# A change to a kernel

A Trainium2 kernel in raw Bass. Each change is traced through the code before it is run; then its result is given, and at the end why.

## The inputs

The reference program's inputs, by name, type and shape:

~~~text
L0_attn_hidden_states: float32 [1, 1024, 256]
L0_attn_Wq: float32 [256, 256]
L0_attn_Wk: float32 [256, 64]
L0_attn_Wv: float32 [256, 64]
L0_attn_Wo: float32 [256, 256]
L0_ffn_gate_w: float32 [60, 256]
L0_ffn_shared_gate_w: float32 [1, 256]
L0_ffn_w13: float32 [60, 352, 256]
L0_ffn_w2: float32 [60, 256, 176]
L0_ffn_se_gate_up_w: float32 [1408, 256]
L0_ffn_se_down_w: float32 [256, 704]
L0_c: float32 [1, 256]
L0_wmod: float32 [256, 1536]
~~~

## The kernel

This version passes the check below. Parts that the changes do not touch are left out, as marked.

~~~python
import concourse.bass as bass
from concourse import mybir
from contextlib import ExitStack
def adaln_layer(nc, x_in, cos_in, sin_in, c_in, wmod_in, wqkv_in, wo_in, wr_in, segu_in, sedn_in,
                w13_in, w2_in, xdisp, ychoice, out):
    f32, bf16, i32, u32 = mybir.dt.float32, mybir.dt.bfloat16, mybir.dt.int32, mybir.dt.uint32
    ALU, ACT, AX = mybir.AluOpType, mybir.ActivationFunctionType, mybir.AxisListType
    S, D = x_in.shape
    P = 128
    NT, NC = S // P, D // P
    HD, NH, NG = 16, 16, 4
    HP = 32
    Q_PARTS, K_PARTS = "hhhmml", "hmlhmh"
    SR = 6 * HD
    SM = SR + 2
    QKV = (NH + 2 * NG) * HD
# ... lines 17 to 24 left out
    MAXOV = (S * TOPK) // P - 1
    EPS = 1e-5
# ... lines 27 to 49 stand in the diff
    N_EMPTY = BUFS + 1
    ctx = ExitStack()
    with ctx:
        def sb(name, shape, dt=f32):
            return ctx.enter_context(nc.sbuf_tensor(name, shape, dt))
# ... lines 55 to 58 left out
        x = sb("x", [P, NT, D])
        xh = sb("xh", [P, NT, RW])
        hT = sb("hT", [P, NC, S])
        qkv = sb("qkv", [P, NT, QKV])
# ... lines 63 to 74 stand in the diff
        wide = sb("wide", [P, NC * 6 * D])
        wqkv = sb("wqkv", [P, NC, QKV])
        wo = sb("wo", [P, NC, D])
        wr = sb("wr", [P, NC, NE + 1])
        segu = sb("segu", [P, NC, 2 * ISH])
# ... lines 80 to 85 stand in the diff
        upper = sb("upper", [P, P], bf16)
        onesb = sb("onesb", [P, P], bf16)
# ... lines 88 to 90 left out
        stats = sb("stats", [P, NT, 6])
        mv = sb("mv", [P, NT, 2])
# ... lines 93 to 99 stand in the diff
        place_i = sb("place_i", [P, TOPK, NT], u32)
        spare_i = sb("spare_i", [P, BUFS], u32)
# ... lines 102 to 111 left out
        KS = SC[:, :].bitcast(bf16)[:, 0:NT * NG * (SM + 2)].rearrange("p (t g c) -> p t g c", t=NT, g=NG)
        crep = SC[:, 1600:1600 + NC * P].rearrange("p (c n) -> p c n", c=NC)
        rt = xh[:, :, :].rearrange("p t n -> p (t n)")[:, 0:16 * (NH + NG) * 4].rearrange("p (k t n) -> p k t n", k=4, t=4)
# ... lines 115 to 122 left out
        wog = wide[:, 0:NC * D].rearrange("p (c n) -> p c n", c=NC)
        AT = qkv[:, :, :].rearrange("p t n -> p (t n)")[:, 0:NT * D].rearrange("p (t n) -> p t n", t=NT)
        QTf = QT[:, :, :].rearrange("p h s -> p (h s)").bitcast(f32)
        SH = QTf[:, 0:NT * D].rearrange("p (t n) -> p t n", t=NT)
# ... lines 127 to 130 left out
        XC = [xh, rows3(QSf[:, 0:NT * RW]), rows3(QSf[:, NT * RW:2 * NT * RW]),
              rows3(qkv[:, :, :].rearrange("p t n -> p (t n)")[:, 0:NT * RW])]
        at = [0]
        def carve(rows, width, n):
            at[0] += width * n
            return [QSf[0:rows, at[0] - width * (n - b):at[0] - width * (n - b) + width] for b in range(n)]
        XG, YS, XGT = carve(P, RW, BUFS), carve(P, D, BUFS), carve(P, D, 2)
        SL, HS, HST = carve(P, I, 2), carve(P, I, 2), carve(IC, 2 * P, 2)
        wmod = wide[:, :].rearrange("p (c n) -> p c n", c=NC)
# ... lines 140 to 146 stand in the diff
        EP = [ps(f"EP{p}", [P, 2, 512]) for p in range(2)]
        M2 = ps("M2", [P, 2, 512])
        PV = ps("PV", [P, 512])
        M3 = ps("M3", [P, 512])
        BANK = [EP[0][:, 0], EP[0][:, 1], EP[1][:, 0], EP[1][:, 1], M2[:, 0], M2[:, 1], PV[:, :], M3[:, :]]
        MR = [BANK[4], BANK[5], BANK[7]]
        ld_x, ld_c, ld_rope, ld_mod = [sem("ld_x0"), sem("ld_x1")], sem("ld_c"), sem("ld_rope"), [sem("ld_mod0"), sem("ld_mod1")]
        ld_qkv, ld_wo, ld_wr, ld_sh = sem("ld_qkv"), sem("ld_wo"), sem("ld_wr"), sem("ld_sh")
        ld_w = [sem(f"ld_w{r}") for r in range(RING // 2)]
# ... lines 156 to 159 left out
        s_var, s_h, s_tr, s_trev = (sem(n) for n in ("s_var", "s_h", "s_tr", "s_trev"))
        s_qkv, s_qkvev, s_rope, s_split, s_qs, s_qa = (sem(n) for n in ("s_qkv", "s_qkvev", "s_rope", "s_split", "s_qs", "s_qa"))
        s_qk, s_qkd, s_qkA, s_qkD = (sem(n) for n in ("s_qk", "s_qkd", "s_qkA", "s_qkD"))
        m_fill, m_free, a_free, s_negm = sem("m_fill"), sem("m_free"), sem("a_free"), sem("s_negm")
        e_fill, e_done, pv_step = sem("e_fill"), sem("e_done"), sem("pv_step")
        s_at, s_atev, s_wog, s_ao, s_x1 = (sem(n) for n in ("s_at", "s_atev", "s_wog", "s_ao", "s_x1"))
# ... lines 166 to 169 left out
        m_xt, m_xtev, m_gu, m_silu, m_h, m_ht, m_htev, m_y, m_yev = (sem(f"m_{n}") for n in ("xt", "xtev", "gu", "silu", "h", "ht", "htev", "y", "yev"))
        o_ld = sem("o_ld")
# ... lines 172 to 183 stand in the diff
            return QS[:, tt1, :, HD * Q_PARTS.index(c):HD * Q_PARTS.index(c) + HD]
        def qk_evac(item, bank):
            h, is_k, j = item
            rows = SM if is_k else SR
            return ((KT if is_k else QT)[0:rows, j:j + 2, 512 * h:512 * h + 512],
                    bank[0:rows, :].bitcast(bf16).rearrange("p (j s) -> p j s", j=2))
        @block.sync
        def _(sp):
            wm = wmod_in.rearrange("(c p) n -> p c n", p=P)
            for h in range(2):
                sp.dma_start(x[:, 4 * h:4 * h + 4, :],
                             x_in[512 * h:512 * h + 512, :].rearrange("(t p) d -> p t d", p=P)).then_inc(ld_x[h], 16)
                if h == 0:
                    sp.dma_start(ccol[:, 0, :], c_in).then_inc(ld_c, 16)
                    sp.dma_start(wmod[:, :, 0:2 * D], wm[:, :, 0:2 * D]).then_inc(ld_mod[0], 16)
# ... lines 199 to 201 left out
            sp.dma_start(wmod[:, :, 2 * D:6 * D], wm[:, :, 2 * D:6 * D]).then_inc(ld_mod[1], 16)
# ... lines 203 to 206 left out
                         sedn_in[0:(NSC - 1) * P, :].rearrange("(c p) n -> p c n", p=P)).then_inc(ld_sh, 16)
            sp.dma_start(sedn[0:SLAST, NSC - 1, :], sedn_in[(NSC - 1) * P:ISH, :]).then_inc(ld_sh, 16)
# ... lines 209 to 222 stand in the diff
                if weights and k % 2 == 0:
                    sp.wait_ge(m_y, e - 2)
                    load_pair(e + 6, (k + 6) % RING)
# ... lines 226 to 229 left out
            def overflow_weights(b, done):
                x = sp.value_load(ovei[0:1, bass.ds(b, 1)], min_val=0, max_val=NE - 1)
                sp.dma_start(w13[:, 0, :], w13_in[bass.ds(x, 1), :, :].rearrange("e p n -> p (e n)")).then_inc(done, 16)
                sp.dma_start(w2[:, 0, :], w2_in[bass.ds(x, 1), :, :].rearrange("e p n -> p (e n)")).then_inc(done, 16)
# ... lines 234 to 236 left out
            for k in range(RING):
# ... lines 238 to 242 left out
            for e in range(NE - RING, NE + 1 - BUFS):
                if e == NE - 6:
                    sp.wait_ge(m_y, NE - RING + 1)
# ... lines 246 to 268 left out
        def _(pool):
# ... lines 270 to 280 left out
            pool.memset(KS[:, :, :, SR:SM], 1.0).then_inc(s_pad, 1)
            pool.wait_ge(s_ident, 2)
            pool.tensor_copy(identb[:, :], ident[:, :]).then_inc(s_ident, 1)
            pool.memset(VA[:, :, :, :], 0.0).then_inc(s_pad, 1)
            pool.wait_ge(s_pad, 2)
            pool.memset(VA[:, :, :, HD:HD + 1], 1.0).then_inc(s_pad, 1)
            pool.wait_ge(s_pad, 3)
            for h in range(2):
                tt = slice(4 * h, 4 * h + 4)
                pool.wait_ge(s_qkvev, 4 * h + 4)
                pool.tensor_copy(VA[:, tt, :, 0:HD],
                                 qkv[:, tt, (NH + NG) * HD:].rearrange("p t (g d) -> p t g d", g=NG)).then_inc(s_va, 1)
            pool.wait_ge(s_qs, 1)
            pool.tensor_tensor(q1, q1, q1_part("h"), ALU.subtract).then_inc(s_qs, 1)
            pool.wait_ge(s_qs, 3)
            pool.tensor_tensor(q1_part("l"), q1, q1_part("m"), ALU.subtract).then_inc(s_qs, 1)
# ... lines 297 to 303 stand in the diff
            pool.tensor_copy(empty[:, :, D].bitcast(u32), spare_i[:, :]).then_inc(empty_ok, 1)
            pool.affine_select(out=upper[:, :], in_=onesb[:, :], compare_op=ALU.is_gt, fill=0.0,
# ... lines 306 to 309 left out
            for h in range(2):
                tt = slice(4 * h, 4 * h + 4)
                pool.wait_ge(s_var2, h + 1)
                pool.tensor_tensor(rstd[:, tt], veps[:, tt], mhalf[:, 0:4], ALU.pow).then_inc(s_rstd, 1)
                pool.wait_ge(s_tr2, 2 * h + 2)
# ... lines 315 to 321 stand in the diff
            pool.wait_ge(s_placed, TOPK)
            pool.wait_ge(s_xc, 2)
            pool.wait_ge(s_slot, 1)
            pool.wait_ge(s_xm, 4)
            for t in range(NT):
                if t == 2:
                    pool.wait_ge(s_slot, 2)
                for k in range(TOPK):
                    i = t * TOPK + k
                    pool.indirect_dma_start(out=xdisp, out_offset=bass.IndirectOffsetOnAxis(ap=sloti[:, i:i + 1], axis=0),
                                            in_=XC[k][:, t, :], in_offset=None).then_inc(s_disp, 16)
            pool.wait_ge(s_sh, EARLY)
            pool.tensor_tensor(x[:, 0:EARLY, :], x[:, 0:EARLY, :], SH[:, 0:EARLY, :], ALU.add).then_inc(s_base, 1)
            def send(e, b, ld, n, sent):
                pool.wait_ge(ld, n)
                if sent is not None:
                    pool.wait_ge(y_st[b], sent)
                pool.tensor_tensor(yplace[:, b:b + 1], XG[b][:, D:RW].bitcast(u32), zero[:, 0:1], ALU.add).then_inc(m_place, 1)
# ... lines 340 to 364 left out
        def _(act):
# ... lines 366 to 374 left out
            def rows_T1(tp):
                act.wait_ge(s_tr, tp + 1)
                modulated(hT, BANK[3 + tp], tp, 0).then_inc(s_trev, 1)
            rows_T1(0)
            rows_T1(1)
            for t in range(NT):
# ... lines 381 to 384 left out
                nc.scalar.activation(qkv[:, t, :], BANK[(7 + t) % 8][:, 0:QKV], ACT.Copy).then_inc(s_qkvev, 1)
            def q_copies(h):
                tt = slice(4 * h, 4 * h + 4)
                for i in (1, 2, 4):
                    o = HD * Q_PARTS.index(Q_PARTS[i])
                    ins = nc.scalar.activation(QS[:, tt, :, HD * i:HD * i + HD], QS[:, tt, :, o:o + HD], ACT.Copy)
                ins.then_inc(s_qa, 1)
            act.wait_ge(s_split, 1)
            q_copies(0)
            act.wait_ge(s_mod, 2)
            for b in range(2):
                nc.scalar.activation(MOD[:, 2 + 2 * b:4 + 2 * b, :], BANK[4 + b].rearrange("p (b n) -> p b n", b=2), ACT.Copy).then_inc(s_modev, 1)
            nc.scalar.activation(modc[:, 3:5, :], BANK[3][:, 2 * NC:4 * NC].rearrange("p (k c) -> p k c", k=2), ACT.Copy).then_inc(s_modev, 1)
            for n, item in enumerate(QK):
# ... lines 399 to 425 stand in the diff
                modulated(h2T, BANK[H2_BANK[tp]], tp, 3).then_inc(s_tr2ev, 1)
            def row_copies(h):
                act.wait_ge(s_xm, 2 * h + 2)
                tt = slice(4 * h, 4 * h + 4)
                for k in range(1, TOPK):
                    ins = nc.scalar.activation(XC[k][:, tt, 0:D], xh[:, tt, 0:D], ACT.Copy)
                ins.then_inc(s_xc, 1)
            def router_exp(h):
                act.wait_ge(s_ld, h + 1)
# ... lines 435 to 466 stand in the diff
            rows_T2(2)
            rows_T2(3)
            router_exp(1)
            nc.scalar.activation(sgate[:, 0, :], sgate[:, 1, :], ACT.Exp, scale=-1.0).then_inc(s_pe, 1)
            def shared_evac(t):
# ... lines 472 to 474 left out
                nc.scalar.activation(shT[:, 0:4, :], BANK[4].rearrange("p (c n) -> p c n", c=4), ACT.Copy)
                nc.scalar.activation(shT[:, 4, :], BANK[5][:, 0:P], ACT.Copy)
                nc.scalar.activation(shT[0:SLAST, 5, :], BANK[5][0:SLAST, P:2 * P], ACT.Copy).then_inc(s_shT, 1)
            def shared_silu(t):
# ... lines 479 to 481 left out
                nc.scalar.activation(shg.rearrange("p (a n) -> p a n", a=2), EP[0][:, :, 0:SHH], ACT.Silu).then_inc(s_silu, 1)
# ... lines 483 to 515 left out
            for t in POOL_TILES:
                act.wait_ge(s_yg[t], 16)
                for k in range(TOPK):
                    nc.scalar.activation(YG[t][:, k, :], YG[t][:, k, :], ACT.Copy, scale=top[:, t, k:k + 1]).then_inc(s_weighted, 1)
        @block.vector
        def _(dve):
            count = [0]
            def then(ins):
                count[0] += 1
                ins.then_inc(dv, 1)
                dve.wait_ge(dv, count[0])
            def statistics(h, var_sem):
# ... lines 528 to 533 left out
                nc.vector.tensor_scalar(veps[:, 4 * h:4 * h + 4], mv[:, 4 * h:4 * h + 4, 1], EPS, None, ALU.add).then_inc(var_sem, 1)
            def normalise(h, done):
                for t in range(4 * h, 4 * h + 4):
                    ins = nc.vector.tensor_scalar(xh[:, t, 0:D], x[:, t, :], mv[:, t, 0:1], rstd[:, t:t + 1], ALU.subtract, ALU.mult)
                ins.then_inc(done, 1)
# ... lines 539 to 549 left out
            for h in range(2):
                dve.wait_ge(s_rstd, h + 1)
                normalise(h, s_h)
                if h == 0:
                    dve.wait_ge(s_mod, 1)
                    nc.vector.tensor_copy(modc[:, 0, :], BANK[0][:, 0:NC])
                    nc.vector.tensor_scalar(modc[:, 1, :], BANK[0][:, NC:2 * NC], 1.0, None, ALU.add).then_inc(s_modc, 1)
            dve.wait_ge(ld_rope, 32)
            dve.wait_ge(s_tr, NT // 2)
            for h in range(2):
                tt = slice(4 * h, 4 * h + 4)
# ... lines 561 to 570 left out
                nc.vector.tensor_tensor(b, R[2], R[3], ALU.add).then_inc(s_rope, 1)
# ... lines 572 to 576 left out
                part = lambda dst, parts, c: dst[:, :, :, HD * parts.index(c):HD * parts.index(c) + HD]
# ... lines 578 to 583 left out
                for src, dst, parts in both:
                    ins = nc.vector.tensor_copy(part(dst, parts, "m"), src)
                then(ins)
                for src, dst, parts in both:
                    ins = nc.vector.tensor_tensor(part(dst, parts, "l"), src, part(dst, parts, "m"), ALU.subtract)
                ins.then_inc(s_split, 1)
                dve.wait_ge(s_split, h + 1)
                for i in range(3, 6):
                    o = HD * K_PARTS.index(K_PARTS[i])
                    ins = nc.vector.tensor_copy(KS[:, tt, :, HD * i:HD * i + HD], KS[:, tt, :, o:o + HD])
                ins.then_inc(s_ks, 1)
            dve.wait_ge(s_qkd, 1)
            dst, src = qk_evac(QK_DVE, BANK[6])
            nc.vector.tensor_copy(dst, src).then_inc(s_qkD, 1)
            ring, taken = [0], [0]
            def take():
                ring[0] += 1
# ... lines 601 to 631 stand in the diff
            for k in (2, 5):
                g0 = gtmp[:, 0, :]
                g1 = gtmp[:, 1, :]
                nc.vector.tensor_scalar(g0, MOD[:, k, :], 0.0, 2.0, ALU.is_ge, ALU.mult)
                then(nc.vector.scalar_tensor_tensor(out=g1, in0=MOD[:, k, :], scalar=-1.0, in1=MOD[:, k, :], op0=ALU.mult, op1=ALU.max))
                then(nc.vector.tensor_scalar(g1, g1, 0.25, None, ALU.max))
# ... lines 638 to 664 stand in the diff
                if t >= 2:
                    dve.wait_ge(s_shtr, t - 1)
                nc.vector.tensor_tensor(shh[t % 2].rearrange("p (a n) -> p a n", a=2), shg.rearrange("p (a n) -> p a n", a=2),
                                        EP[1][:, :, 0:SHH], ALU.mult).then_inc(s_shh, 1)
            def shared_out(t):
                dve.wait_ge(s_dn, t + 1)
                nc.vector.scalar_tensor_tensor(out=SH[:, t, :], in0=BANK[6 + t % 2][:, 0:D], scalar=sgate[:, 0, t:t + 1],
# ... lines 672 to 675 left out
            def router(h):
                tt = slice(4 * h, 4 * h + 4)
                wide4 = lambda v: v[:, tt].unsqueeze(2).to_broadcast([P, 4, NE])
                dve.wait_ge(s_lg, h + 1)
                then(nc.vector.reduce_max(mxl[:, tt], lg[:, tt, 0:NE], AX.X))
                nc.vector.tensor_copy(sgate[:, 1, tt], lg[:, tt, NE])
                nc.vector.tensor_tensor(probs[:, tt, :], lg[:, tt, 0:NE], wide4(mxl), ALU.subtract).then_inc(s_ld, 1)
                dve.wait_ge(s_pe, 2 * h + 1)
                then(nc.vector.reduce_sum(sml[:, tt], probs[:, tt, :], AX.X))
                then(nc.vector.reciprocal(sml[:, tt], sml[:, tt]))
                then(nc.vector.tensor_tensor(probs[:, tt, :], probs[:, tt, :], wide4(sml), ALU.mult))
# ... lines 687 to 694 left out
                then(nc.vector.tensor_copy(topf[:, tt, :], topi[:, tt, :]))
# ... lines 696 to 699 left out
                nc.vector.tensor_reduce(out=mask[:, tt, :], in_=OH[:, tt].rearrange("p t k e -> p t e k"), axis=AX.X, op=ALU.max).then_inc(s_mask, 1)
# ... lines 701 to 707 stand in the diff
            then(nc.vector.tensor_scalar(sgate[:, 1, :], sgate[:, 0, :], 1.0, None, ALU.add))
# ... lines 709 to 720 left out
            then(nc.vector.reduce_sum(nov, gt, AX.X))
            then(nc.vector.tensor_tensor_scan(inc, ones[:, 0:NE], nov, 0.0, ALU.mult, ALU.add))
            then(nc.vector.tensor_tensor(off, inc, nov, ALU.subtract))
# ... lines 724 to 751 left out
            def rows_T(e1, b):
                dve.wait_ge(m_xt, e1)
                nc.vector.tensor_copy(XGT[b], BANK[2 + b][:, 0:D]).then_inc(m_xtev, 1)
# ... lines 755 to 757 left out
            def result(e, k, sent):
# ... lines 759 to 761 left out
                nc.vector.tensor_tensor(YS[k % BUFS], BANK[6 + k % 2][:, 0:D], MOD[:, 5, :], ALU.mult).then_inc(m_yev, 1)
# ... lines 763 to 814 left out
        def _(pe):
            mm, tr = nc.tensor.matmul, nc.tensor.transpose
            I_ = ident[:, :]
            def transpose_tiles(src, bank, tp):
                for t in range(2):
                    for c in range(NC):
                        o = (t * NC + c) * P
                        ins = tr(bank[:, o:o + P], src[:, 2 * tp + t, c * P:(c + 1) * P], I_)
                return ins
# ... lines 824 to 835 left out
            def rows_T1(tp):
                pe.wait_ge(s_h, tp // 2 + 1)
                transpose_tiles(xh, BANK[3 + tp], tp).then_inc(s_tr, 1)
# ... lines 839 to 842 left out
            for t in range(NT):
# ... lines 844 to 846 left out
                pe.wait_ge(s_trev, max(t // 2 + 1, t - 3))
                for c in range(NC):
                    ins = mm(BANK[(7 + t) % 8][:, 0:QKV], hT[:, c, t * P:(t + 1) * P], wqkv[:, c, :], start=c == 0, stop=c == NC - 1)
# ... lines 850 to 852 left out
            for b in range(2):
                for c in range(NC):
                    mm(BANK[4 + b], crep[:, c, :], wmod[:, c, 512 * (1 + b):512 * (2 + b)], start=c == 0, stop=c == NC - 1)
            mod_columns(3, BANK[3]).then_inc(s_mod, 1)
            def transpose_qk(item, bank, done):
                h, is_k, j = item
                b = bank.bitcast(bf16)
                for i in range(2):
                    for t in range(4):
                        src = (KS[:, 4 * h + t, j + i, 0:SM] if is_k else QS[:, 4 * h + t, j + i, :])
# ... lines 863 to 873 stand in the diff
            for n in range(QK_FIRST):
                if n == 1:
                    pe.wait_ge(s_qa, 1)
                if n == 3:
                    pe.wait_ge(s_modev, 3)
                transpose_qk(QK[n], BANK[n], s_qk)
            pe.wait_ge(s_ks, 2)
# ... lines 881 to 984 stand in the diff
                    for c in range(NC):
                        ins = mm(BANK[6][:, t * (NE + 1):(t + 1) * (NE + 1)], h2T[:, c, t * P:(t + 1) * P], wr[:, c, :],
                                 start=c == 0, stop=c == NC - 1)
                return ins
            def shared_half(t, part, a):
                for c in range(NC):
                    o = part * ISH + a * SHH
                    ins = mm(EP[part][:, a, 0:SHH], h2T[:, c, t * P:(t + 1) * P], segu[:, c, o:o + SHH], start=c == 0, stop=c == NC - 1)
                return ins
            def shared_in(t, part, done):
                if t:
                    pe.wait_ge(s_shh if part else s_silu, t)
                shared_half(t, part, 0)
# ... lines 998 to 1004 stand in the diff
            shared_half(0, 0, 0)
            project(2)
            project(3)
# ... lines 1008 to 1015 left out
            def ranks():
                pe.wait_ge(s_mask, 2)
                for t in range(NT):
                    for s in range(t):
                        mm(BANK[7][:, t * NE:(t + 1) * NE], onesb[:, :], mask[:, s, :], start=s == 0, stop=False)
# ... lines 1021 to 1125 left out
def kernel(**inputs):
# ... lines 1127 to 1130 left out
    S, D = a["attn_hidden_states"].shape[1:]
    P, NC = 128, D // 128
    E, I2, _ = a["ffn_w13"].shape
# ... lines 1134 to 1162 left out
~~~

## The check

Each version is built for the chip and then run in the instruction-level simulator with its race detector on. The run must end, and the outputs must be finite and agree with the reference within bounds. A version can fail by a data race, a semaphore race, a deadlock, NaN or inf, wrong values, a read of memory that it has not written, or a refusal by the build. The simulator fills memory that was never written with NaN and refuses most reads of bytes that still belong to an earlier tile. The race detector takes semaphore waits and drains, with what follows from them, as order. Queue order serves between TensorE's matmuls and transposes, except in the row-tile case below; on another engine it does not order a compute instruction's write after an earlier compute instruction's read, whatever the distance. It also counts as data races, when nothing orders them, two engines on one PSUM bank and 32-partition quadrant, reads included; two matmuls from different row tiles of one tiling mode into one bank and quadrant; and two Pool instructions in which different Q7 cores both read or both write the same 16 partitions, the cores being counted from each operand's start partition. A wait on an engine's compute instruction covers its earlier compute instructions. Most reads of SBUF or PSUM bytes last written under another tensor's name are refused, padding included.

## Change 1, to the kernel above

~~~diff
--- before.py
+++ after.py
@@ -27,23 +27,39 @@
     RING = 10
     LAPS = NE // RING
     BUFS = 5
-    U = 2 * NG
-    LEAD = NT + 1
-    STEPS = U * NT
-    Q_FILL, O_FILL = [4 * LEAD + 2], []
-    fills = 4 * LEAD + 2
+    BLOCKS = 2 * NG
+    UNITS = 4 * BLOCKS
+    STEPS = 2 * UNITS
+    LEAD = 4
+    QK = [(0, True, 0), (0, False, 0), (0, False, 2), (0, True, 2), (1, True, 2), (0, False, 4), (0, False, 6)]
+    QK_FIRST = 4
+    QK_DVE = (1, True, 0)
+    QK_STEP = {0: (1, False, 0), 1: (1, False, 2), 6: (1, False, 4), 8: (1, False, 6), 14: (0, False, 8), 16: (0, False, 10),
+               22: (1, False, 8), 24: (1, False, 10), 30: (0, False, 12), 32: (0, False, 14), 38: (1, False, 12), 40: (1, False, 14)}
+    AT_STEP, WO_STEP = STEPS - 5, {STEPS - 4: 0, STEPS - 3: 1}
+    Q_FILL, O_FILL, K_FILL, AT_FILL, WO_FILL = [4 * LEAD + 1], [], {}, [], []
+    fills = 4 * LEAD + 1
     for n in range(STEPS):
         half = 2 * (n + LEAD < STEPS)
         fills += half
         if n % NT == 2 and n > NT:
             fills += 1
             O_FILL.append(fills)
-        if n % NT == NT - 1 and n < STEPS - 1:
-            fills += 2
+        if n % 2 and n < STEPS - 1:
+            fills += 1
             Q_FILL.append(fills)
         fills += half
+        if n in QK_STEP:
+            fills += 1
+            K_FILL[n] = fills
+        if n == AT_STEP:
+            fills += 2
+            AT_FILL += [fills - 1, fills]
+        if n in WO_STEP:
+            fills += 1
+            WO_FILL.append(fills)
     EARLY = NT - 1
-    AT_BANK, WO_BANK, H2_BANK = (4, 5, 5, 7), (7, 4, 4, 5), (5, 7, 7, 4)
+    AT_BANK, WO_BANK, H2_BANK = (None, None, 5, 7), (None, None, 4, 5), (5, 7, 7, 4)
     NB = xdisp.shape[0] // P
     POOL_TILES = (2, 5)
     RW = D + 1
@@ -63,12 +79,11 @@
         QS = sb("QS", [P, NT, NH, SR], bf16)
         QT = sb("QT", [P, NH, S], bf16)
         KT = sb("KT", [P, NG, S], bf16)
-        MS = sb("MS", [P, 2, 4, 4, 2], bf16)
-        negm = sb("negm", [P, 2, 4, 4])
+        MS = sb("MS", [P, 2, 4, 2], bf16)
+        negm = sb("negm", [P, 2, 4])
         SC = sb("SC", [P, 2048])
         VA = sb("VA", [P, NT, NG, HP])
         QSf = QS[:, :, :, :].rearrange("p t h c -> p (t h c)").bitcast(f32)
-        PT = [QSf[:, 2048 * b:2048 * b + 2048].rearrange("p (j q) -> p j q", j=4) for b in range(3)]
         OT = sb("OT", [P, 512])
         MOD = sb("MOD", [P, 6, D])
         modc = sb("modc", [P, 6, NC])
@@ -80,6 +95,8 @@
         sedn = sb("sedn", [P, NSC, D])
         w13 = sb("w13", [P, RING, NC * I13])
         w2 = sb("w2", [IC, RING, 2 * D])
+        ringf = w13[:, :, :].rearrange("p r n -> p (r n)")
+        PT = [ringf[:, 2048 * b:2048 * b + 2048].rearrange("p (i q) -> p i q", i=4) for b in range(3)]
         ident = sb("ident", [P, P])
         identb = sb("identb", [P, P], bf16)
         ones = sb("ones", [P, P])
@@ -93,7 +110,7 @@
         veps = sb("veps", [P, NT])
         mhalf = sb("mhalf", [P, NT])
         rstd = sb("rstd", [P, NT])
-        mx = sb("mx", [P, 2, 4, 4, 2])
+        mx = sb("mx", [P, 2, 4, 2])
         rsum = sb("rsum", [P, 2, 4, 4])
         iota_i = sb("iota_i", [P, NE], i32)
         iotaf = sb("iotaf", [P, NE])
@@ -140,7 +157,6 @@
         shg = wide[:, 0:ISH]
         shh = [wide[:, ISH * (1 + b):ISH * (2 + b)] for b in range(2)]
         shT = wide[:, 3 * ISH:3 * ISH + NSC * P].rearrange("p (c n) -> p c n", c=NSC)
-        ringf = w13[:, :, :].rearrange("p r n -> p (r n)")
         KTf = KT[:, :, :].rearrange("p h s -> p (h s)").bitcast(f32)
         YG = [v[:, TOPK * D * b:TOPK * D * (b + 1)].rearrange("p (k n) -> p k n", k=TOPK)
               for v, b in [(ringf, b) for b in range(NT - 2)] + [(KTf, 0), (KTf, 1)]]
@@ -172,12 +188,11 @@
         s_yg = [sem(f"s_yg{t}") for t in range(NT)]
         s_acc, s_fin, out_st, dv, s_xm, s_base, s_finp, s_weighted, s_raw = sem("s_acc"), sem("s_fin"), sem("out_st"), sem("dv"), sem("s_xm"), sem("s_base"), sem("s_finp"), sem("s_weighted"), sem("s_raw")
         block = ctx.enter_context(nc.Block())
-        def q_unit(n):
-            return divmod(n, 2)
-        QK = [(0, True, 0), (0, False, 0), (0, False, 2), (0, True, 2)] + [(0, False, j) for j in range(4, NH, 2)] + \
-             [(1, False, 0), (1, False, 2), (1, True, 2)] + [(1, False, j) for j in range(4, NH, 2)]
-        QK_FIRST, QK_H1 = 4, 10
-        QK_DVE = (1, True, 0)
+        def q_unit(b):
+            return divmod(b, 2)
+        def unit(u):
+            g, qh = q_unit(u // 4)
+            return g, (4 * qh + u % 4) * P
         tt1 = slice(NT // 2, NT)
         q1 = qkv[:, tt1, 0:NH * HD].rearrange("p t (h d) -> p t h d", d=HD)
         def q1_part(c):
@@ -209,14 +224,15 @@
             def load_pair(e, k):
                 sp.dma_start(w13[:, k:k + 2, :], w13_in[bass.ds(e, 2), :, :].rearrange("e p n -> p e n")).then_inc(ld_w[k // 2], 16)
                 sp.dma_start(w2[:, k:k + 2, :], w2_in[bass.ds(e, 2), :, :].rearrange("e p n -> p e n")).then_inc(ld_w[k // 2], 16)
-            for k in range(0, RING, 2):
-                load_pair(k, k)
             sp.wait_ge(empty_ok, 2)
             full = NB - NB % BUFS
             for b in range(BUFS):
                 sp.dma_start(xdisp[0:full * P, :].rearrange("(a b p) n -> b p a n", b=BUFS, p=P)[b],
                              empty[:, b, :].unsqueeze(1).to_broadcast([P, full // BUFS, RW])).then_inc(empty_st, 16)
             sp.dma_start(xdisp[full * P:, :].rearrange("(b p) n -> p b n", p=P), empty[:, 0:NB - full, :]).then_inc(empty_st, 16)
+            sp.wait_ge(pv_step, STEPS)
+            for k in range(0, RING, 2):
+                load_pair(k, k)
             def load_rows(e, b):
                 sp.dma_start(XG[b], xdisp[bass.ds(e * P, P), :]).then_inc(xg_ld[b], 16)
             def expert(e, k, weights, rows):
@@ -297,7 +313,7 @@
             pool.memset(zero[:, :], 0).then_inc(s_place, 1)
             pool.iota(place_i[:, :, :], pattern=[[1, TOPK], [TOPK * P, NT]], base=0, channel_multiplier=TOPK).then_inc(s_place, 1)
             pool.iota(spare_i[:, :], pattern=[[P, BUFS]], base=S * TOPK, channel_multiplier=1).then_inc(s_place, 1)
-            pool.wait_ge(s_qk, QK_H1 + 3)
+            pool.wait_ge(s_qk, 5)
             pool.wait_ge(s_qkd, 1)
             pool.memset(empty[:, :, 0:D], 0.0).then_inc(empty_ok, 1)
             pool.wait_ge(s_place, 3)
@@ -315,7 +331,7 @@
                 pool.tensor_tensor(xh[:, tt, 0:D], xh[:, tt, 0:D], MOD[:, 4:5, :].to_broadcast([P, 4, D]), ALU.mult).then_inc(s_xm, 1)
                 pool.wait_ge(s_xm, 2 * h + 1)
                 pool.tensor_tensor(xh[:, tt, 0:D], xh[:, tt, 0:D], MOD[:, 3:4, :].to_broadcast([P, 4, D]), ALU.add).then_inc(s_xm, 1)
-            pool.wait_ge(s_at, NT // 2)
+            pool.wait_ge(s_at, 2)
             for k in range(TOPK):
                 pool.tensor_copy(XC[k][:, :, D].bitcast(u32), place_i[:, k, :]).then_inc(s_placed, 1)
             pool.wait_ge(empty_st, 16 * N_EMPTY)
@@ -399,27 +415,21 @@
                 if n == QK_FIRST - 1:
                     act.wait_ge(s_rope, 2)
                     nc.scalar.activation(q1_part("h"), q1, ACT.Copy).then_inc(s_qs, 1)
-                if n == QK_FIRST:
+                if n == QK_FIRST + 1:
                     act.wait_ge(s_qs, 2)
                     nc.scalar.activation(q1_part("m"), q1, ACT.Copy).then_inc(s_qs, 1)
-                if n == QK_H1:
-                    act.wait_ge(s_qs, 4)
-                    q_copies(1)
                 act.wait_ge(s_qk, n + 1)
                 dst, src = qk_evac(item, BANK[n % 4])
                 nc.scalar.activation(dst, src, ACT.Copy).then_inc(s_qkA, 1)
             def take_max(u):
-                g, qh = q_unit(u)
-                for i in range(2):
-                    f = Q_FILL[u] - 1 + i
-                    act.wait_ge(m_fill, f)
-                    src = MR[(f - 1) % 3][SR:SM, :].bitcast(bf16).rearrange("p (j s) -> p j s", j=2)
-                    nc.scalar.activation(QT[SR:SM, 4 * g + 2 * i:4 * g + 2 * i + 2, 512 * qh:512 * qh + 512], src, ACT.Copy).then_inc(a_free, 1)
-            def attention_T(tp):
-                act.wait_ge(s_at, tp + 1)
+                g, q0 = unit(u)
+                act.wait_ge(m_fill, Q_FILL[u])
+                src = MR[(Q_FILL[u] - 1) % 3][SR:SM, 0:2 * P].bitcast(bf16).rearrange("p (j s) -> p j s", j=4)
+                nc.scalar.activation(QT[SR:SM, 4 * g:4 * g + 4, q0:q0 + P], src, ACT.Copy).then_inc(a_free, 1)
+            def attention_T(tp, bank):
                 for c in range(NC):
                     ins = nc.scalar.activation(hT[:, c, 256 * tp:256 * tp + 256].rearrange("p (t n) -> p t n", t=2),
-                                               BANK[AT_BANK[tp]].rearrange("p (t c n) -> p t c n", t=2, c=NC)[:, :, c, :], ACT.Copy)
+                                               bank.rearrange("p (t c n) -> p t c n", t=2, c=NC)[:, :, c, :], ACT.Copy)
                 ins.then_inc(s_trev, 1)
             def rows_T2(tp):
                 act.wait_ge(s_tr2, tp + 1)
@@ -435,32 +445,40 @@
                 tt = slice(4 * h, 4 * h + 4)
                 nc.scalar.activation(probs[:, tt, :], probs[:, tt, :], ACT.Exp).then_inc(s_pe, 1)
             take_max(0)
+            act.wait_ge(s_qs, 4)
+            q_copies(1)
             for n in range(STEPS):
                 for p in range(2):
                     if p == 1 and n % NT == 1 and n > NT:
-                        u = n // NT - 1
-                        act.wait_ge(pv_step, NT * (u + 1))
-                        if u:
-                            act.wait_ge(m_fill, O_FILL[u - 1])
+                        b = n // NT - 1
+                        act.wait_ge(pv_step, NT * (b + 1))
+                        if b:
+                            act.wait_ge(m_fill, O_FILL[b - 1])
                         nc.scalar.activation(OT[:, :], PV[:, :], ACT.Copy).then_inc(s_atev, 1)
-                    if p == 1 and n % NT == NT - 1 and n < STEPS - 1:
-                        take_max(n // NT + 1)
+                    if p == 1 and n % 2 and n < STEPS - 1:
+                        take_max(n // 2 + 1)
                     act.wait_ge(e_fill, 2 * n + p + 1)
                     if n >= 3 and p == 0:
                         act.wait_ge(pv_step, n - 2)
                     nc.scalar.activation(PT[n % 3][:, 2 * p:2 * p + 2, :], EP[p][:, :, :], ACT.Exp, scale=HD ** -0.5).then_inc(e_done, 1)
-                if n == STEPS - 5:
-                    attention_T(0)
-                    attention_T(1)
+                if n in QK_STEP:
+                    act.wait_ge(m_fill, K_FILL[n])
+                    dst, src = qk_evac(QK_STEP[n], MR[(K_FILL[n] - 1) % 3])
+                    nc.scalar.activation(dst, src, ACT.Copy).then_inc(a_free, 1)
+                if n == AT_STEP:
+                    for tp in range(2):
+                        act.wait_ge(m_fill, AT_FILL[tp])
+                        attention_T(tp, MR[(AT_FILL[tp] - 1) % 3])
             act.wait_ge(pv_step, STEPS)
-            act.wait_ge(m_fill, O_FILL[U - 2])
+            act.wait_ge(m_fill, O_FILL[BLOCKS - 2])
             nc.scalar.activation(OT[:, :], PV[:, :], ACT.Copy).then_inc(s_atev, 1)
             act.wait_ge(s_mod1, 1)
             rows_T2(0)
             rows_T2(1)
             router_exp(0)
-            attention_T(2)
-            attention_T(3)
+            for tp in (2, 3):
+                act.wait_ge(s_at, tp - 1)
+                attention_T(tp, BANK[AT_BANK[tp]])
             row_copies(0)
             act.wait_ge(s_gate, 1)
             nc.scalar.activation(shg.rearrange("p (a n) -> p a n", a=2), EP[0][:, :, 0:SHH], ACT.Copy).then_inc(s_raw, 1)
@@ -601,31 +619,49 @@
                 taken[0] += 1
                 dve.wait_ge(m_fill, ring[0])
                 return MR[(ring[0] - 1) % 3]
-            def row_max(k, heads):
-                u, s = divmod(k, NT)
-                for j in heads:
-                    src = take()
-                    nc.vector.reduce_max(mx[:, u % 2, s // 2, j, s % 2:s % 2 + 1], src, AX.X).then_inc(m_free, 1)
-            def minus_max(u):
-                dve.wait_ge(m_free, taken[0])
+            def row_max(k, i):
+                u, s = divmod(k, 2)
+                src = take()
+                nc.vector.reduce_max(mx[:, u % 2, 2 * s + i // 2, i % 2:i % 2 + 1], src, AX.X).then_inc(m_free, 1)
+            def minus_max(u, stage):
                 m, part = negm[:, u % 2], MS[:, u % 2]
-                then(nc.vector.tensor_reduce(out=m, in_=mx[:, u % 2], axis=AX.X, op=ALU.max, negate=True))
-                then(nc.vector.tensor_copy(part[:, :, :, 0], m))
-                nc.vector.tensor_tensor(part[:, :, :, 1], m, part[:, :, :, 0], ALU.subtract).then_inc(s_negm, 1)
+                if stage == 0:
+                    dve.wait_ge(m_free, taken[0])
+                    ins = nc.vector.tensor_reduce(out=m, in_=mx[:, u % 2], axis=AX.X, op=ALU.max, negate=True)
+                else:
+                    dve.wait_ge(dv, count[0])
+                    if stage == 1:
+                        ins = nc.vector.tensor_copy(part[:, :, 0], m)
+                    else:
+                        nc.vector.tensor_tensor(part[:, :, 1], m, part[:, :, 0], ALU.subtract).then_inc(s_negm, 1)
+                        return
+                count[0] += 1
+                ins.then_inc(dv, 1)
+            def first_maxima(k):
+                for i in range(2):
+                    if k % 2 == 0 and 0 < k <= STEPS:
+                        minus_max(k // 2 - 1, i)
+                    if k < STEPS:
+                        row_max(k, i)
+                if k % 2 == 0 and 0 < k <= STEPS:
+                    minus_max(k // 2 - 1, 2)
+            def last_maxima(k):
+                if k < STEPS:
+                    row_max(k, 2)
+                    row_max(k, 3)
             def take_output(u):
                 g, qh = q_unit(u)
                 bank = take()
-                if u == U - 1:
+                if u == BLOCKS - 1:
                     bank = BANK[4]
                 o = bank.rearrange("p (t j c) -> p t j c", t=4, j=4)
                 then(nc.vector.reciprocal(rsum[:, u % 2], o[:, :, :, HD]))
                 nc.vector.tensor_tensor(AT[:, 4 * qh:4 * qh + 4, 4 * HD * g:4 * HD * (g + 1)].rearrange("p t (j d) -> p t j d", j=4),
                                         o[:, :, :, 0:HD], rsum[:, u % 2].unsqueeze(3).to_broadcast([P, 4, 4, HD]), ALU.mult).then_inc(m_free, 1)
             for k in range(LEAD):
-                row_max(k, (2, 3, 0, 1))
-                if k % NT == NT - 1:
-                    minus_max(k // NT)
-            ring[0] += 2
+                first_maxima(k)
+                last_maxima(k)
+            ring[0] += 1
             dve.wait_ge(s_modev, 3)
             nc.vector.tensor_scalar(MOD[:, 4, :], MOD[:, 4, :], 1.0, None, ALU.add)
             nc.vector.tensor_scalar(modc[:, 4, :], modc[:, 4, :], 1.0, None, ALU.add).then_inc(s_mod1, 1)
@@ -638,27 +674,32 @@
                 then(nc.vector.scalar_tensor_tensor(out=MOD[:, k, :], in0=g0, scalar=-1.0, in1=g1, op0=ALU.add, op1=ALU.mult))
             dve.wait_ge(ld_wo, 16)
             nc.vector.tensor_tensor(wog[:, :, :], wo[:, :, :], MOD[:, 2:3, :].to_broadcast([P, NC, D]), ALU.mult).then_inc(s_wog, 1)
-            for n in range(STEPS):
-                k = n + LEAD
-                if k < STEPS:
-                    row_max(k, (2, 3))
-                if n % NT == 2 and n > NT:
-                    take_output(n // NT - 1)
-                if n % NT == NT - 1 and n < STEPS - 1:
-                    ring[0] += 2
-                if k < STEPS:
-                    row_max(k, (0, 1))
-                    if k % NT == NT - 1:
-                        minus_max(k // NT)
             def second_norm(h):
                 for tp in (2 * h, 2 * h + 1):
-                    dve.wait_ge(s_ao, tp + 1)
+                    if h == 0:
+                        dve.wait_ge(m_fill, WO_FILL[tp])
+                        bank = MR[(WO_FILL[tp] - 1) % 3]
+                    else:
+                        dve.wait_ge(s_ao, tp - 1)
+                        bank = BANK[WO_BANK[tp]]
                     nc.vector.tensor_tensor(x[:, 2 * tp:2 * tp + 2, :], x[:, 2 * tp:2 * tp + 2, :],
-                                            BANK[WO_BANK[tp]].rearrange("p (t n) -> p t n", t=2), ALU.add).then_inc(s_x1, 1)
+                                            bank.rearrange("p (t n) -> p t n", t=2), ALU.add).then_inc(s_x1, 1)
                 dve.wait_ge(s_x1, 2 * h + 2)
                 statistics(h, s_var2)
                 dve.wait_ge(s_rstd, h + 3)
                 normalise(h, s_h2)
+            for n in range(STEPS - 4):
+                k = n + LEAD
+                first_maxima(k)
+                if n % NT == 2 and n > NT:
+                    take_output(n // NT - 1)
+                if n % 2 and n < STEPS - 1:
+                    ring[0] += 1
+                last_maxima(k)
+                if n in QK_STEP:
+                    ring[0] += 1
+                if n == AT_STEP:
+                    ring[0] += 2
             def shared_mul(t):
                 dve.wait_ge(s_silu, t + 1)
                 dve.wait_ge(s_up, t + 1)
@@ -701,7 +742,8 @@
             dve.wait_ge(empty_st, 16 * N_EMPTY)
             dve.wait_ge(s_iota, 2)
             second_norm(0)
-            take_output(U - 1)
+            ring[0] = WO_FILL[-1]
+            take_output(BLOCKS - 1)
             router(0)
             second_norm(1)
             router(1)
@@ -863,11 +905,6 @@
                         o = (4 * i + t) * P
                         ins = tr(b[0:SM if is_k else SR, o:o + P], src, identb[:, :])
                 ins.then_inc(done, 1)
-            def transpose_later(n):
-                if n == QK_H1:
-                    pe.wait_ge(s_qa, 2)
-                pe.wait_ge(s_qkA, n - 3)
-                transpose_qk(QK[n], BANK[n % 4], s_qk)
             pe.wait_ge(s_qkvev, NT)
             pe.wait_ge(s_ident, 3)
             pe.wait_ge(s_ks, 1)
@@ -881,104 +918,123 @@
             transpose_qk(QK_DVE, BANK[6], s_qkd)
             pe.wait_ge(s_qkA, 3)
             pe.wait_ge(s_qkD, 1)
-            took = []
-            def fill(taker):
-                n = len(took)
-                took.append(taker)
+            freed = []
+            counts = {"D": 0, "A": 0}
+            def fill(taker, value=None):
+                n = len(freed)
+                if value is None:
+                    counts[taker] += 1
+                    freed.append((m_free if taker == "D" else a_free, counts[taker]))
+                else:
+                    freed.append((taker, value))
                 if n >= 3:
-                    pe.wait_ge(took[n - 3], took[:n - 2].count(took[n - 3]))
+                    pe.wait_ge(freed[n - 3][0], freed[n - 3][1])
                 return MR[n % 3]
-            def scores_for_max(k, heads):
-                u, s = divmod(k, NT)
-                g, qh = q_unit(u)
-                q0 = (4 * qh + s // 2) * P
-                for j in heads:
-                    mm(fill(m_free), QT[0:SR, 4 * g + j, q0:q0 + P], KT[0:SR, g, 512 * (s % 2):512 * (s % 2) + 512], start=True, stop=True).then_inc(m_fill, 1)
+            def ring_empty():
+                for s, value in freed[-3:]:
+                    pe.wait_ge(s, value)
+            def scores_for_max(k, first):
+                u, s = divmod(k, 2)
+                g, q0 = unit(u)
+                for i in (first, first + 1):
+                    mm(fill("D"), QT[0:SR, 4 * g + 2 * s + i // 2, q0:q0 + P], KT[0:SR, g, 512 * (i % 2):512 * (i % 2) + 512],
+                       start=True, stop=True).then_inc(m_fill, 1)
             def transpose_max(u):
                 pe.wait_ge(s_negm, u + 1)
-                for i in range(2):
-                    b = fill(a_free).bitcast(bf16)
-                    for j in range(2):
-                        for t in range(4):
-                            o = (4 * j + t) * P
-                            ins = tr(b[SR:SM, o:o + P], MS[:, u % 2, t, 2 * i + j, :], identb[:, :])
-                    ins.then_inc(m_fill, 1)
+                b = fill("A").bitcast(bf16)
+                for j in range(4):
+                    ins = tr(b[SR:SM, j * P:(j + 1) * P], MS[:, u % 2, j, :], identb[:, :])
+                ins.then_inc(m_fill, 1)
             def transpose_output(u):
                 pe.wait_ge(s_atev, u + 1)
-                b = fill(m_free)
-                if u == U - 1:
+                b = fill("D")
+                if u == BLOCKS - 1:
                     b = BANK[4]
                 for t in range(4):
                     ins = tr(b[:, t * P:(t + 1) * P], OT[:, t * P:(t + 1) * P], I_)
                 ins.then_inc(m_fill, 1)
             def scores(n, p):
-                u, tt = divmod(n, NT)
-                g, qh = q_unit(u)
+                u = n // 2
+                g, q0 = unit(u)
                 if n:
                     pe.wait_ge(e_done, 2 * (n - 1) + p + 1)
                 for i in range(2):
-                    j = 2 * p + i
-                    ins = mm(EP[p][:, i, :], KT[0:SM, g, tt * P:(tt + 1) * P], QT[0:SM, 4 * g + j, 512 * qh:512 * qh + 512], start=True, stop=True)
+                    t = 4 * (n % 2) + 2 * p + i
+                    ins = mm(EP[p][:, i, :].rearrange("p (j q) -> p j q", j=4), KT[0:SM, g, t * P:(t + 1) * P],
+                             QT[0:SM, 4 * g:4 * g + 4, q0:q0 + P], start=True, stop=True)
                 ins.then_inc(e_fill, 1)
             def output(n):
-                u, tt = divmod(n, NT)
-                g, qh = q_unit(u)
+                u = n // 2
+                g, _ = unit(u)
                 pe.wait_ge(e_done, 2 * n + 2)
-                if tt == 0 and u:
-                    pe.wait_ge(s_atev, u)
-                for j in range(4):
-                    ins = mm(PV[HP * j:HP * j + HP, :], VA[:, tt, g, :], PT[n % 3][:, j, :], start=tt == 0, stop=tt == NT - 1)
+                if n % NT == 0 and n:
+                    pe.wait_ge(s_atev, n // NT)
+                for i in range(4):
+                    for j in range(4):
+                        ins = mm(PV[HP * j:HP * j + HP, (u % 4) * P:(u % 4 + 1) * P], VA[:, 4 * (n % 2) + i, g, :],
+                                 PT[n % 3][:, i, j * P:(j + 1) * P], start=n % 2 == 0 and i == 0, stop=n % 2 == 1 and i == 3)
                 ins.then_inc(pv_step, 1)
             def attention_T(tp):
-                transpose_tiles(AT, BANK[AT_BANK[tp]], tp).then_inc(s_at, 1)
+                if tp < 2:
+                    transpose_tiles(AT, fill(s_trev, NT // 2 + tp + 1), tp).then_inc(m_fill, 1)
+                else:
+                    transpose_tiles(AT, BANK[AT_BANK[tp]], tp).then_inc(s_at, 1)
             def project(tp):
                 pe.wait_ge(s_wog, 1)
                 pe.wait_ge(s_trev, NT // 2 + tp + 1)
+                bank, done = (fill(s_x1, tp + 1), m_fill) if tp < 2 else (BANK[WO_BANK[tp]], s_ao)
                 for t in range(2):
                     for c in range(NC):
-                        ins = mm(BANK[WO_BANK[tp]][:, t * D:(t + 1) * D], hT[:, c, (2 * tp + t) * P:(2 * tp + t + 1) * P],
+                        ins = mm(bank[:, t * D:(t + 1) * D], hT[:, c, (2 * tp + t) * P:(2 * tp + t + 1) * P],
                                  wog[:, c, :], start=c == 0, stop=c == NC - 1)
-                ins.then_inc(s_ao, 1)
+                ins.then_inc(done, 1)
             def rows_T2(tp):
                 pe.wait_ge(s_h2, tp // 2 + 1)
                 transpose_tiles(xh, BANK[H2_BANK[tp]], tp).then_inc(s_tr2, 1)
-            LATER = {0: (4, 5), 1: (6, 7), 2: (8, 9), 4: (10, 11), 5: (12, 13), 6: (14, 15), 7: (16, 17), 8: (18,)}
+            def transpose_later(n):
+                pe.wait_ge(s_qkA, n - 3)
+                transpose_qk(QK[n], BANK[n % 4], s_qk)
             for k in range(LEAD):
-                if k == NT:
-                    pe.wait_ge(s_qkA, QK_H1 + 2)
-                scores_for_max(k, (2, 3, 0, 1))
-                for n in LATER.get(k, ()):
-                    transpose_later(n)
+                scores_for_max(k, 0)
+                scores_for_max(k, 2)
+                if QK_FIRST + k < len(QK):
+                    transpose_later(QK_FIRST + k)
             transpose_max(0)
+            maxima_in = counts["A"]
             pe.wait_ge(s_qkA, len(QK))
             pe.wait_ge(s_va, 2)
             for n in range(STEPS):
                 k = n + LEAD
-                u = n // NT
-                if n % NT == 0:
-                    pe.wait_ge(a_free, 2 * u + 2)
+                if n % 2 == 0:
+                    pe.wait_ge(a_free, maxima_in)
                 scores(n, 0)
                 if k < STEPS:
-                    scores_for_max(k, (2, 3))
+                    scores_for_max(k, 0)
                 if n % NT == 2 and n > NT:
-                    transpose_output(u - 1)
-                if n % NT == NT - 1 and n < STEPS - 1:
-                    transpose_max(u + 1)
+                    transpose_output(n // NT - 1)
+                if n % 2 and n < STEPS - 1:
+                    transpose_max(n // 2 + 1)
+                    maxima_in = counts["A"]
                 scores(n, 1)
                 if k < STEPS:
-                    scores_for_max(k, (0, 1))
+                    scores_for_max(k, 2)
+                if n in QK_STEP:
+                    if n == 0:
+                        pe.wait_ge(s_qa, 2)
+                    transpose_qk(QK_STEP[n], fill("A"), m_fill)
                 if n:
                     output(n - 1)
-                if n == STEPS - 5:
-                    pe.wait_ge(m_free, took.count(m_free))
+                if n == AT_STEP:
+                    pe.wait_ge(m_free, counts["D"])
                     attention_T(0)
                     attention_T(1)
-                if n in (STEPS - 4, STEPS - 3):
-                    project(n - STEPS + 4)
+                if n in WO_STEP:
+                    project(WO_STEP[n])
+            ring_empty()
             rows_T2(0)
             rows_T2(1)
             output(STEPS - 1)
-            transpose_output(U - 1)
+            transpose_output(BLOCKS - 1)
             def logits(tiles):
                 for t in tiles:
                     pe.wait_ge(s_tr2ev, t // 2 + 1)
@@ -998,7 +1054,7 @@
                 shared_half(t, part, 1).then_inc(done, 1)
             pe.wait_ge(ld_wr, 16)
             logits(range(NT // 2)).then_inc(s_lg, 1)
-            pe.wait_ge(m_free, took.count(m_free))
+            pe.wait_ge(m_free, counts["D"])
             attention_T(2)
             attention_T(3)
             pe.wait_ge(ld_sh, 48)
~~~

### Trace

1. The hunks in order.
   - Constants: units of 128 queries replace units of 512. `BLOCKS`=8, `UNITS`=32, `STEPS`=64, `LEAD`=4. `QK` and `QK_STEP` are set, and fill indices are computed in `Q_FILL`, `O_FILL`, `K_FILL`, `AT_FILL`, `WO_FILL`.
   - Buffers: `MS`, `negm`, `mx` shrink. `PT` moves from `QS` to `w13` (`ringf`).
   - Helpers: `q_unit` and the new `unit`.
   - SP: `load_pair` of the ring goes after `pv_step >= STEPS`.
   - Pool: `s_qk` threshold becomes 5, `s_at` threshold becomes 2.
   - ACT: one `take_max` copy per unit, `q_copies(1)` moved, evacuation of `QK_STEP` and `AT_FILL` fills.
   - DVE: `row_max`, staged `minus_max`, `first_maxima`/`last_maxima`, the main loop as `range(STEPS - 4)`, `second_norm` on ring banks.
   - PE: `fill` with a `freed` list, new score and output loops, transposes and projections through the ring.

2. Sizes. `transpose_tiles` fills a 512-column bank with two tiles of NC*128, so NC=2 and D=256. `modulated` pairs and `SH` fit NT=8, S=1024. `PT` needs 3*2048 = 6144 fp32 per partition. `YG` takes `ringf[TOPK*D*b ...]` for six b. With TOPK=4 that also ends at 6144, so the region exists if TOPK is 4; its definition is left out. `PT` is a view of `w13`, so names agree.

3. Could the weight loads overwrite `PT` still being read? `sp.wait_ge(pv_step, STEPS)` stands before `load_pair`, and `pv_step` comes on the last matmul of `output(63)`. PE matmuls complete in program order by the Trainium skill's TensorE page, so all `PT` reads are over. Closed.

4. `empty` is zeroed after `s_qk >= 5`. If it lies over `SC`, the `KS` reads matter: key items are n=0, 3, 4 and `QK_DVE`. The fifth `s_qk` is n=4, and `s_qkd` covers the other. Closed. Where `empty` lies is left out.

5. Heads in time? Block b has g=b//2, qh=b%2. Block 1 (g 0, qh 1) has units 4 to 7, first maxima at k=8, thus n=4. Its Q heads come at steps 0 and 1, and each ring fill is freed by `a_free`, which a fill three later waits for. Many fills lie between. Block 7: k=56, n=52, heads at steps 38 and 40. Closed. At n=0 PE waits `s_qa >= 2`, met by `q_copies(1)` after `s_qs >= 4`. ACT gives `s_qs` 1 at n=3 and 3 at n=5, Pool gives 2 and 4.

6. PV accumulation. Unit u writes columns `(u%4)*P` on quadrant j, start only at even n, i=0. A start clears bits of the whole bank on that quadrant (the Trainium skill's PSUM page). Do other units have open groups there? Unit u ends at odd n before unit u+1 starts, so finished data keep their values. The copy into `OT` waits `pv_step >= 8(b+1)`, and the next block waits `s_atev`. Closed.

7. `PT` slot reuse: at n>=3 ACT waits `pv_step >= n-2`, meaning `output(n-3)` is done, and that one read slot n%3. Closed.

8. Maxima counting, start. `first_maxima(k)` calls `minus_max(k//2 - 1, ...)` where k is even and `0 < k <= STEPS`. The lead loop has k=0..3: only k=2 acts, stages 0 and 1 in the i loop, stage 2 after it. Stage 2 does `.then_inc(s_negm, 1)`, giving 1. PE `transpose_max(0)` waits `s_negm >= 1`. Met.

9. Reuse of `mx`/`negm`. Unit 1's `minus_max` comes at k=4 and reads parity 1 while `row_max(4)` writes parity 0. Unit 0's reduce was waited by `dv` at stage 1. `MS` of parity 0 is rewritten for unit 2 at k=6, after DVE waited `m_fill` for fills issued after `transpose_max(0)`. Closed.

10. Maxima counting, middle. At n=0, k=4, DVE issues `minus_max(1)` and `s_negm` becomes 2. PE at n=1 calls `transpose_max(1)`, waiting for 2. At n=30, k=34, `minus_max(16)` gives 17, and PE at n=31 calls `transpose_max(16)`, waiting for 17. The pace matches.

11. Maxima counting, last. DVE runs `for n in range(STEPS - 4)`, so n=0..59 and k=4..63. The even k are 4..62, thus units 1..30. With unit 0 that makes 31 increments of `s_negm`. Unit 31 needs k=64, that is n=60, which this loop does not reach. PE: `if n % 2 and n < STEPS - 1: transpose_max(n // 2 + 1)` runs at n=61 with u=31 and executes `pe.wait_ge(s_negm, 32)`.

12. Does something else raise `s_negm`? The only printed increment is stage 2 of `minus_max`, called only from `first_maxima`. That is called from the lead loop and this loop. After the loop come `wait empty_st`, `s_iota`, `second_norm(0)`, `ring[0] = WO_FILL[-1]`, `take_output(BLOCKS - 1)`, `router(0)`. The left-out lines nearby are unchanged, while `first_maxima` is a new name. So `s_negm` stops at 31.

13. Who waits on whom? PE stalls at n=61 before `scores(61, 1)` and before `project(1)`, which is the fill `WO_FILL[1]`. In `second_norm(0)` DVE passes tp=0 (`WO_FILL[0]`, issued at n=60), then waits `m_fill >= WO_FILL[1]`, which PE never issues. ACT stalls in `take_max(31)` on `Q_FILL[31]`. SP waits `pv_step >= 64`. No path releases them.

14. The remaining places. AT reads at step 59 follow `m_free >= counts["D"]`, which includes `take_output(6)` from n=58, and blocks 0, 2, 4, 6 make the qh=0 half complete. Pool's `s_at >= 2` matches the two increments of tp 2 and 3. No earlier fault appears.

15. Forecast: the wait for `s_negm` 32 cannot be met on any schedule, since only 31 increments are issued. No race found in the printed lines comes before it, so a hang near step 61 is expected.

Verdict before the run: it deadlocks (chance of passing: 4 in 100).

### Result

The version deadlocked.

~~~text
DeadlockException: Deadlock detected!
simulate(): machine quiescent with 29 timeline(s) still parked — deadlock:
  core 0 I-1261: parked on SemWait { wait: SyncWait { sync_type: semaphore, id: 148, ant_name: Some("m_fill"), wait_mode: sem_ge_imm, wait_value: Some(310), wait_reg: None }, receive_overhead_ns: 8 }
  core 0 I-2380: parked on SemWait { wait: SyncWait { sync_type: semaphore, id: 148, ant_name: Some("m_fill"), wait_mode: sem_ge_imm, wait_value: Some(311), wait_reg: None }, receive_overhead_ns: 7 }
[cut]
~~~

## Trying a fix

Steps 11 to 13 found this fault. Wait value 310 is `Q_FILL[31]`, ACT's wait in `take_max(31)`; 311 is `WO_FILL[1]`, DVE's in `second_norm(0)`. PE would issue both at n=61, after `s_negm` 32, but `range(STEPS - 4)` stops at 31. The message is cut after these two.

~~~diff
--- before.py
+++ after.py
@@ -689,5 +689,5 @@
                 dve.wait_ge(s_rstd, h + 3)
                 normalise(h, s_h2)
-            for n in range(STEPS - 4):
+            for n in range(STEPS - 3):
                 k = n + LEAD
                 first_maxima(k)
~~~

At n=60, k=64 adds only the three stages of `minus_max(31)`: `row_max` is guarded by `k < STEPS`, and no ring skip or output falls there. `s_negm` reaches 32, so PE can issue fills 310 and 311. Parity 1 of `MS` was last read for unit 29, before the fills DVE has taken. The tail then uses fill 312 consistently. The risk is a fault in the tail or in left-out views that the hang hid. Chance of passing: 77 in 100.

The patched version passed the check.

The pass confirms that the missing trip n=60 was the fault and that no second one lay behind it in the check; on a chip the patched version was not run. The patch cures the fault: it supplies unit 31's negated maxima together with the increment. It gives up no overlap and no part of the change. The printed lines show no other place with the same slip.

## Why change 1 failed

A wait for at least a count is met only if the program issues that many increments; the Trainium skill's page on debugging hangs lists unsatisfiable semaphore waits as a cause. Before the change, `minus_max(k // NT)` ran in the same trip as its unit's last `row_max`, so a loop covering every k below `STEPS` was enough. By the code, a chip would hang too; the version was not run on one.

The trace in hindsight. The forecast was right. Step 11 decided it, step 12 excluded another source, and step 13 named the ACT and DVE waits. Step 2 rested on the left-out `TOPK`, and step 4 on the left-out place of `empty`. The deadlock alone does not settle those, but the patched version, one line apart, passed the check, so in the simulator the doubts of steps 2 to 9 and 14 are closed; on a chip they were not tested.

To carry over. When a software-pipelined loop is shortened, and its last stage finishes the previous unit one trip later, count the increments of its semaphore over lead loop and main loop against the largest value the consumer waits for.
